# A change to a kernel

A Trainium2 kernel in raw Bass. Each change is traced through the code before it is run; then its result is given, and at the end why.

## The inputs

From the reference program:

~~~python
kernel_name = 'mk_perceiver_d2_seqx_r4_8c0ce6'
~~~

The reference program's inputs, by name, type and shape:

~~~text
x: float32 [2, 256, 256]
ctx_1024: float32 [2, 4096, 256]
mask_1x1xSxS2_ik1: int32 [1, 1, 256, 4096]
L0_xattn_wq: float32 [256, 256]
L0_xattn_wk: float32 [256, 256]
L0_xattn_wv: float32 [256, 256]
L0_xattn_wo: float32 [256, 256]
L0_xattn_rel_bias: float32 [32, 16]
L0_attn_W_in: float32 [256, 1024]
L0_attn_conv_w: float32 [512, 1, 4]
L0_attn_conv_b: float32 [512]
L0_attn_W_x: float32 [512, 33]
L0_attn_A_log: float32 [512, 16]
L0_attn_D_param: float32 [512]
L0_attn_W_out: float32 [512, 256]
L0_ffn_W_r: float32 [256, 256]
L0_ffn_W_k: float32 [256, 256]
L0_ffn_W_v: float32 [256, 256]
L0_ffn_mu_r: float32 [256]
L0_ffn_mu_k: float32 [256]
L1_xattn_Wq: float32 [256, 256]
L1_xattn_bq: float32 [256]
L1_xattn_Wk: float32 [256, 256]
L1_xattn_bk: float32 [256]
L1_xattn_Wv: float32 [256, 256]
L1_xattn_bv: float32 [256]
L1_xattn_Wo: float32 [256, 256]
L1_xattn_bo: float32 [256]
L1_attn_time_decay: float32 [256]
L1_attn_time_first: float32 [256]
L1_attn_key_w: float32 [256, 256]
L1_attn_value_w: float32 [256, 256]
L1_attn_recep_w: float32 [256, 256]
L1_attn_out_w: float32 [256, 256]
L1_ffn_w_gate: float32 [1024, 256]
L1_ffn_w_up: float32 [1024, 256]
L1_ffn_w_down: float32 [256, 1024]
~~~

## The kernel

This version passes the check below. Parts that the changes do not touch are left out, as marked.

~~~python
from contextlib import ExitStack
import numpy as np
import concourse.bass as bass
from concourse import mybir
F32 = mybir.dt.float32
BF16 = mybir.dt.bfloat16
I32 = mybir.dt.int32
ALU = mybir.AluOpType
ACT = mybir.ActivationFunctionType
AX = mybir.AxisListType
B, T, D = 2, 256, 256
S = 4096
H, DH = 16, 16
R = B * T
RT = R // 128
# ... lines 16 to 22 left out
VW = DH + 1
ROWS = 6 * DH
# ... lines 25 to 48 left out
def units_at(L, k, j, part):
    first = total(L, OWN if j >= OWN else 0, j) + sum(UNITS_AT[L][j][:part])
    first, k = (first, k + 2) if j >= OWN else (first + LEAD[L], k + 1)
    return [(k, first + m) for m in range(UNITS_AT[L][j][part] if k < STEPS else 0)]
# ... lines 53 to 61 left out
def build(nc, A, out):
    ctx = ExitStack()
    with ctx:
# ... lines 65 to 67 left out
        def sem(name):
            if name not in sems:
                sems[name] = ctx.enter_context(nc.semaphore(name))
            return sems[name]
        k_dram = [nc.dram_tensor(f"k_parts{L}", (H, 3 * DH, B * S), BF16, kind="Internal").ap() for L in range(2)]
        v_dram = [nc.dram_tensor(f"v_ones{L}", (NG, 128, B * NT * HG * VW), F32, kind="Internal").ap() for L in range(2)]
        q_dram = [nc.dram_tensor(f"q_parts{L}", (3, H * DH, R), BF16, kind="Internal").ap() for L in range(2)]
# ... lines 75 to 77 left out
        xnT = sb("xnT", [128, KC, R], F32)
# ... lines 79 to 85 left out
        stats = sb("stats", [128, RT, 6], F32)
        mv = sb("mv", [128, RT, 2], F32)
        vare = sb("vare", [128, RT], F32)
        nhalf = sb("nhalf", [128, RT], F32)
        rstd = sb("rstd", [128, RT], F32)
        mx = sb("mx", [128, 8, 8], F32)
        mneg = sb("mneg", [128, 8], F32)
        mres = sb("mres", [128, 8], F32)
        mparts = sb("mparts", [128, 3, 8], BF16)
        zr = sb("zr", [128, 64], F32)
        cols = sb("cols", [128, 64], F32)
        fsc = sb("fsc", [128, 48], F32)
        acoef = sb("acoef", [128, DC * NS], F32)
        Kz = [sb(f"Kz{b}", [128, HG, S], BF16) for b in range(B)]
        Tz = sb("Tz", [128, H * 3 * CH], BF16)
        Vz = sb("Vz", [128, B, NT * HG * VW], F32)
        Qz = sb("Qz", [128, H * R], BF16)
        Pz = sb("Pz", [128, 8960], F32)
        OT = sb("OT", [128, NG, R], F32)
        PS = ctx.enter_context(nc.psum_tensor("PS", [128, 8, 512], F32))
        K0, K1 = (Kz[b][:, :, :].rearrange("p h s -> p (h s)").bitcast(F32) for b in range(B))
        Vf = Vz[:, :, :].rearrange("p a b -> p (a b)")
        Qf = Qz[:, :].bitcast(F32)
        OTf = OT[:, :, :].rearrange("p g r -> p (g r)")
        junk = Pz[:, 8192:8960].bitcast(BF16).rearrange("p (a n) -> p a n", a=3)
        def probs(i):
            return Pz[:, 1024 * (i % 4):1024 * (i % 4) + 1024]
        def ctxb(s):
            return Pz[:, 1024 * s:1024 * s + 1024].rearrange("p (k s) -> p k s", k=KC)
        def kb(s, half, part):
            o = 2048 + 1536 * s + 256 * (3 * half + part)
            return Pz[:, o:o + 256].bitcast(BF16)
        def kres(half):
            return Pz[:, 5120 + 512 * half:5632 + 512 * half]
        def vb(s):
            return Pz[:, 6144 + 1088 * s:6144 + 1088 * s + 1088].rearrange("p (g w) -> p g w", g=NG)
        def tile3(zone, o, c, n):
            return zone[:, o:o + c * n].rearrange("p (c n) -> p c n", c=c)
        wk = [tile3(Vf, 0, KC, D), tile3(K0, 0, KC, D)]
        wv = [tile3(Vf, 512, KC, D), tile3(K0, 512, KC, D)]
        wq = [tile3(Vf, 1024, KC, D), tile3(Pz, 1536, KC, D)]
        win = tile3(K0, 1536, KC, 2 * DI)
        wx = tile3(K0, 3584, DC, 2 * NS + 1)
        wout = tile3(K0, 3716, DC, D)
        wr = tile3(Pz, 0, KC, D)
        wkey = tile3(Pz, 512, KC, D)
        wval = tile3(Pz, 1024, KC, D)
        relb = Vf[0:NB, 1600:1600 + H]
        onehot = Vf[0:NB, 1664:1664 + 2 * VEC]
        bvec = OTf[0:H, 128:128 + 2 * VEC]
        bpad = Vf[0:H, 2944:2944 + 128 + 2 * VEC]
        bias_rows = Tz[:, 4 * S:4 * S + 2 * HG * RW].bitcast(F32).rearrange("p (h n) -> p h n", n=RW)
        bias_cols = Tz[:, 4 * S + 2 * HG * RW:4 * S + 2 * HG * (RW + TW)].bitcast(F32).rearrange("p (h n) -> p h n", n=TW)
        bjunk = Pz[:, 8320:8320 + CH].bitcast(BF16).rearrange("p (a n) -> p a n", a=2)
        qf = [tile3(K1, 0, 2, R), tile3(Pz, 2048, 2, R)]
        qr = [tile3(K1, 1024, 2, R), tile3(Pz, 3072, 2, R)]
        qpart = [[tile3(z, o + 512 * a, 2, R // 2).bitcast(BF16) for a in range(3)] for z, o in ((K1, 2048), (Qf, 0))]
        bo_row = Pz[:, 8640:8896]
        maskall = Tz[:, 0:4 * S]
        masks = Tz[:, 0:2 * S].rearrange("p (t s) -> p t s", t=2)
        maskTs = Tz[:, 2 * S:4 * S].rearrange("p (i t) -> p i t", i=NT)
        gateq = Tz[:, 4 * S:4 * S + KC * FI].rearrange("p (k n) -> p k n", k=KC)
        upq = Tz[:, 4 * S + KC * FI:4 * S + 2 * KC * FI].rearrange("p (k n) -> p k n", k=KC)
        downq = Tz[:, 4 * S + 2 * KC * FI:4 * S + 2 * KC * FI + FC * D].rearrange("p (k n) -> p k n", k=FC)
        maski = [Pz[:, 4096 + 1024 * s:5120 + 1024 * s].bitcast(I32) for s in range(2)]
        XW = T + 3
        xin = K1[:, 0:DC * B * XW].rearrange("p (m b t) -> p m b t", m=DC, b=B)
        xc = tile3(K1, 2072, DC, R)
        uu = tile3(K1, 4120, DC, R)
        dt = K1[:, 6168:6680]
        abar = [PS[:, 2 + m_ % 2, :] for m_ in range(DC)]
        dbx = [tile3(Vf, 2048, DC, R), tile3(K1, 2072, DC, R)]
        res = tile3(Qf, 0, DC, R)
        Bc = [Qf[:, 2048:2560], Qf[:, 2560:3072]]
        tmp = Qf[:, 3072:3584]
        tmp2 = Qf[:, 3584:4096]
        hc = tile3(OTf, 0, DC, R)
        bcp = Tz[0:96, 24064:24576]
        bt32 = Pz[0:32, 8320:8576].bitcast(BF16)
        yg = tile3(K1, 0, DC, R)
        xcd = hc
        ysum = [PS[:, m_, :] for m_ in range(2)] + \
            [Tz[:, 4 * S + 1024 * m_:4 * S + 1024 * m_ + 1024].bitcast(F32) for m_ in range(2)]
        xr = tile3(Vf, 0, KC, R)
        xk = tile3(Vf, 1024, KC, R)
        rg = tile3(Vf, 2048, RT, D)
        ka = tile3(Qf, 0, KC, R)
        kq = tile3(Qf, 1024, KC, R)
        gated = tile3(Qf, 2048, RT, D)
        CB, CD, CW = 0, 4, 8
        CMR, CMK, CNR, CNK = 24, 26, 28, 30
        CBQ, CBK, CBV = 32, 34, 36
        CTD, CTF, CDP = 40, 42, 44
        def col(c):
            return cols[:, c:c + 1]
        block = ctx.enter_context(nc.Block())
        chain = [0]
        def mark(i_):
            chain[0] += 1
            i_.then_inc(sem("dve_chain"), 1)
        def settle(e):
            e.wait_ge(sem("dve_chain"), chain[0])
        def link(e, i_):
            mark(i_)
            settle(e)
        def kv_load(e, L, i, s):
            e.dma_start(ctxb(s), A["ctxT"][bass.ds(2 * i + s, 1)].rearrange("o p k s -> (o p) k s")).then_inc(sem(f"kv_ctx{s}"), 16)
        def kv_load_ahead(e, L, i, s):
            e.wait_ge(sem("kv_vps"), 2 * (2 * i + s + NCH * L + 1))
            kv_load(e, L, i + 1, s)
        def kv_store(e, L, i, s):
            c = 2 * i + s
            for half in range(2):
                e.wait_ge(sem(f"kv_lo{half}"), c + NCH * L + 2)
                for part in range(3):
                    dst = k_dram[L].rearrange("h (a d) s -> h a d s", a=3)[8 * half:8 * half + 8, part, :, bass.ds(c * CH, CH)]
                    e.dma_start(dst, kb(s, half, part)).then_inc(sem(f"kv_kstored{s}"), 16)
# ... lines 203 to 206 left out
        def kv_pe(e, L, i, s, between=None):
# ... lines 208 to 226 left out
        def kv_value_tile(s, half, st):
            t = 2 * half + st
            to = vb(s).rearrange("p g (t h w) -> p g t h w", t=4, w=VW)[:, :, t, :, 0:DH]
            return to, PS[:, 6, st * D:st * D + D].rearrange("p (g h d) -> p g h d", g=NG, d=DH)
        def kv_act_hi(e, L, i, s, half):
# ... lines 232 to 235 left out
            e.activation(kb(s, half, 0), PS[:, 4 + half, :], ACT.Identity,
                         bias=col(CBK + half) if L else 0.0).then_inc(sem(f"kv_hi{half}"), 1)
# ... lines 238 to 255 left out
        def kv_dve(e, L, i, s, between=None):
            c = 2 * i + s + NCH * L
            for half in range(2):
# ... lines 259 to 262 left out
                if L == 0:
                    e.tensor_tensor(kres(half), PS[:, 4 + half, :], kb(s, half, 0), ALU.subtract)\
                        .then_inc(sem(f"kv_res{half}"), 1)
                else:
                    e.scalar_tensor_tensor(out=kres(half), in0=PS[:, 4 + half, :], scalar=col(CBK + half),
                                           in1=kb(s, half, 0), op0=ALU.add, op1=ALU.subtract)\
# ... lines 269 to 279 left out
        def kv_pool(e, L, i, s):
            c = 2 * i + s + NCH * L
            for half in range(2):
                e.wait_ge(sem(f"kv_mid{half}"), c + 1)
                e.tensor_tensor(kb(s, half, 2), kres(half), kb(s, half, 1), ALU.subtract)\
                    .then_inc(sem(f"kv_lo{half}"), 1)
        def kv_begin(e, L):
            for s in range(2):
                v = vb(s).rearrange("p g (t w) -> p g t w", w=VW)
                for g in range(NG):
                    e.memset(v[:, g, :, DH:VW], 1.0).then_inc(sem("kv_ones"), 1)
            e.wait_ge(sem("kv_ones"), 2 * NG * (L + 1))
        def kv_credits(e):
            for half in range(2):
                e.sem_inc(sem(f"kv_res{half}"), 1)
                e.sem_inc(sem(f"kv_lo{half}"), 1)
            e.sem_inc(sem("kv_vcopied"), 2)
            for s in range(2):
                e.sem_inc(sem(f"kv_kstored{s}"), 96)
                e.sem_inc(sem(f"kv_vstored{s}"), 16)
        def ln_half(e, k, h):
            rows = (2 * h, 2 * h + 1)
            for r in rows:
                mark(e.bn_stats(stats[:, r, :], x[:, r, :]))
            settle(e)
            for r in rows:
                mark(e.bn_aggr(mv[:, r, :], stats[:, r, :]))
            settle(e)
            e.tensor_scalar(vare[:, 2 * h:2 * h + 2], mv[:, 2 * h:2 * h + 2, 1], EPS, None, ALU.add)\
                .then_inc(sem("ln_var"), 1)
        def ln_dve(e, k, transposed=True):
            for r in range(RT):
                if r % 2 == 0:
                    e.wait_ge(sem("ln_rstd"), 2 * k + r // 2 + 1)
                e.tensor_scalar(xn[:, r, :], x[:, r, :], mv[:, r, 0:1], rstd[:, r:r + 1], ALU.subtract, ALU.mult)\
                    .then_inc(sem("ln_norm"), 1)
            if transposed:
                e.wait_ge(sem("ln_tps"), 2 * k + 2)
                e.tensor_copy(xnT[:, 1, :], PS[:, 1, :]).then_inc(sem("ln_T"), 1)
        def ln_pool(e, k):
            for h in range(2):
                e.wait_ge(sem("ln_var"), 2 * k + h + 1)
                e.tensor_tensor(rstd[:, 2 * h:2 * h + 2], vare[:, 2 * h:2 * h + 2], nhalf[:, 2 * h:2 * h + 2], ALU.pow)\
                    .then_inc(sem("ln_rstd"), 1)
        def keep_busy(e, n, bank=6):
            for _ in range(n):
                e.matmul(PS[:, bank, :].rearrange("p (a n) -> p a n", n=128), identb[:, :],
                         identb[:, :].unsqueeze(1).broadcast_to([128, 4, 128]), start=True, stop=True,
                         skip_group_check=True)
        def ln_pe(e, k):
            for r in range(RT):
                e.wait_ge(sem("ln_norm"), RT * k + r + 1)
                for c in range(KC):
                    m = e.transpose(PS[:, c, r * 128:r * 128 + 128], xn[:, r, c * 128:c * 128 + 128], identf[:, :])
                    if r == RT - 1:
                        m.then_inc(sem("ln_tps"), 1)
            if k:
                keep_busy(e, 5)
        def ln_act(e, k):
            e.wait_ge(sem("ln_tps"), 2 * k + 1)
            e.activation(xnT[:, 0, :], PS[:, 0, :], ACT.Identity).then_inc(sem("ln_T"), 1)
        def q_pe(e, L, k):
            e.wait_ge(sem("ln_T"), 2 * (k + 1))
            e.wait_ge(sem(f"ld_wq{L}"), 16)
            for half in range(2):
                for c in range(KC):
# ... lines 346 to 373 stand in the diff
                e.dma_start(to, of).then_inc(sem(f"q_loaded{g}"), 16)
        UBANK = (4, 5, 7)
        def at_group(g, scale, more=0):
            return g[0] * scale + (g[1] * scale + more)
        def at_step(L, g, b, scale, more=0):
            return at_group(g, 2 * scale, (2 * NG * L + b) * scale + more)
        def at_load_keys(e, L, g, b, q):
            w = S // 4
            for rows in (3 * DH, 2 * DH, DH):
                r0 = {3: 0, 2: 3, 1: 5}[rows // DH] * DH
                src = k_dram[L][bass.ds(at_group(g, HG), HG), 0:rows, b * S + q * w:b * S + q * w + w]
                e.dma_start(Kz[b][r0:r0 + rows, :, q * w:q * w + w], src.rearrange("h r s -> r h s"))\
                    .then_inc(sem(f"at_k{b}{q}"), 16)
        def at_load_values(e, L, g, b, q):
            w = QT * HG * VW
            o = b * NT * HG * VW + q * w
            src = v_dram[L][bass.ds(at_group(g, 1), 1), :, o:o + w].rearrange("g p w -> (g p) w")
            e.dma_start(Vz[:, b, q * w:q * w + w], src).then_inc(sem(f"at_v{b}{q}"), 16)
        def at_load(e, L, g, b, also=None):
            for q in range(4):
                e.wait_ge(sem("at_pv"), at_step(L, g, b, NT, QT * (q + 1) + 4 - 2 * NT))
                at_load_keys(e, L, g, b, q)
                at_load_values(e, L, g, b, q)
                if also:
                    also(q)
        def unit_bank(L, k, u):
            return UBANK[bank_turn(L, UNITS * k + u) % 3]
        def rows_bank(L, k):
            return UBANK[(rows_before(L, k) + k) % 3]
        def at_count(L, k, scale, more=0):
            return (STEPS * L + k) * scale + more
        def at_pe_unit(e, L, k, u, bank=None):
            g, b = divmod(k, 2)
            q, hh, tt, c = unit(u)
            if u % (UNITS // 4) == 0:
                e.wait_ge(sem(f"at_k{b}{q}"), 48 * (NG * L + g + 1))
            if b == 0 and u == 0:
                e.wait_ge(sem(f"q_loaded{g}"), 6 * 16 * (L + 1))
            n = UNITS * k + u
            since = (n - DONE[L]) % UNITS if n >= UNITS + DONE[L] else UNITS
            if since == 2:
                e.wait_ge(sem("at_qrows"), at_count(L, k - 1, 2, 2))
            else:
                e.wait_ge(sem("at_seen"), at_count(L, k, UNITS, u + 1 + (since < 2)))
            o = (HG * g + hh) * R + b * T + tt * 128
            e.matmul(PS[:, unit_bank(L, k, u) if bank is None else bank, :], Qz[0:ROWS, o:o + 128],
                     Kz[b][0:ROWS, hh, c * CH:c * CH + CH], start=True, stop=True).then_inc(sem("at_unit"), 1)
        def at_pe_rows(e, L, k):
            e.wait_ge(sem("at_mparts"), at_count(L, k, 1, 1))
            e.wait_ge(sem("at_seen"), at_count(L, 0, UNITS, rows_before(L, k) + 1))
            for hh in range(HG):
                p0 = 96 - 32 * (hh // 2)
                for tt in range(2):
# ... lines 427 to 430 left out
        def at_pe_scores(e, L, k, i):
# ... lines 432 to 435 left out
            for hh in range(HG):
# ... lines 437 to 444 left out
                q = (HG * g + hh) * R + b * T
# ... lines 446 to 461 left out
        def at_pe_units(e, L, k, j, part):
            for kk, u in units_at(L, k, j, part):
                at_pe_unit(e, L, kk, u)
        def at_pe_step(e, L, k):
            for j in range(NT // 2):
                if j == ROWS_AT and k + 1 < STEPS:
                    at_pe_rows(e, L, k + 1)
                for part in range(2):
                    at_pe_units(e, L, k, j, part)
                    if j < NT // 2 - 1:
                        at_pe_scores(e, L, k, 2 * j + 2 + part)
                    elif k + 1 < STEPS:
                        at_pe_scores(e, L, k + 1, part)
# ... lines 475 to 477 left out
                for part in range(2):
                    at_pe_values(e, L, k, 2 * j + part)
        def at_dve_unit(e, L, k, u, bank=None):
# ... lines 481 to 487 left out
            if L == 0 and c == 0:
                o = RW - CH - 128 * (1 - tt)
                e.sem_inc(sem("at_turn"), 1)
                e.tensor_tensor_reduce(bjunk[:, u // 2 % 2, :], ps, bias_rows[:, hh, o:o + CH][:, ::-1], 1.0, LOWEST,
                                       ALU.add, ALU.max, to).then_inc(sem("at_seen"), 1)
            elif L == 0:
                e.tensor_reduce(to, ps, AX.X, ALU.max).then_inc(sem("at_seen"), 1)
            else:
                e.sem_inc(sem("at_turn"), 1)
                e.tensor_tensor_reduce(junk[:, u % 3, :], ps, masks[:, tt, c * CH:c * CH + CH], 1.0, LOWEST,
                                       ALU.add, ALU.max, to).then_inc(sem("at_seen"), 1)
        def at_dve_bias(e, k, i):
# ... lines 500 to 504 left out
            for half in range(2):
                ps = PS[:, 2 * (i % 2) + half, :].rearrange("p (h t) -> p h t", t=T)[:, :, t0:T]
                e.tensor_tensor(ps, ps, bias_cols[:, 2 * half:2 * half + 2, o:o + T - t0][:, :, ::-1], ALU.add)\
                    .then_inc(sem("at_biased"), 1)
        def at_dve_units(e, L, k, j, part):
            for kk, u in units_at(L, k, j, part):
                at_dve_unit(e, L, kk, u)
        def at_dve_step(e, L, k):
            for j in range(NT // 2):
                if j == OWN and k + 1 < STEPS:
                    at_dve_top(e, L, k + 1)
                for part in range(2):
                    at_dve_units(e, L, k, j, part)
                    if L == 0 and j == 0 and part == 0:
                        at_dve_bias(e, k, 2)
                    if L == 0 and j == NT // 2 - 1 and k + 1 < STEPS:
                        at_dve_bias(e, k + 1, part)
                at_dve_units(e, L, k, j, 2)
        def at_dve_top(e, L, k):
# ... lines 524 to 528 left out
            e.tensor_tensor(mres[:, :], mneg[:, :], mparts[:, 0, :], ALU.subtract).then_inc(sem("at_top"), 1)
# ... lines 530 to 532 left out
            e.tensor_tensor(mparts[:, 2, :], mres[:, :], mparts[:, 1, :], ALU.subtract)\
                .then_inc(sem("at_mparts"), 1)
        def at_act_rows(e, L, k):
            g, b = divmod(k, 2)
            e.wait_ge(sem("at_rows"), at_count(L, k, 1, 1))
            for m_ in range(2):
                p0 = 96 - 32 * m_
                o = (HG * g + 2 * m_) * R
                to = Qz[96:99, o:o + 2 * R].rearrange("p (h r) -> p h r", h=2)
# ... lines 542 to 655 left out
        FIN_PARTS = [(g, 0, R) for g in range(NG - 1)] + [(NG - 1, 0, T), (NG - 1, T, R)]
        FIN_ROWS = [(g, r) for g in range(NG) for r in range(RT) if (g, r) < (NG - 1, RT // 2)]
        zwide = Tz[:, 22528:22528 + 2 * R].bitcast(F32)
        def fin_pe_sums(e, L, n):
            g, lo, hi = FIN_PARTS[n]
            e.wait_ge(sem("at_ocopied"), at_count(L, 2 * g + 2 * hi // R, 1, 2))
            e.wait_ge(sem("fin_o"), len(FIN_PARTS) * L + n)
            for r in range((hi - lo) // 128):
                m = e.matmul(PS[:, 7, r * HG:r * HG + HG], OT[:, g, lo + r * 128:lo + r * 128 + 128], zsel[:, :],
                             start=True, stop=True)
            m.then_inc(sem("fin_z"), 1)
        def fin_pe_spread(e, L, n):
            g, lo, hi = FIN_PARTS[n]
            e.wait_ge(sem("fin_zwide"), len(FIN_PARTS) * L + n + 1)
            for r in range((hi - lo) // 128):
# ... lines 671 to 696 left out
        def fin_dve_part(e, L, n):
            g, lo, hi = FIN_PARTS[n]
            w = (hi - lo) // 32
            e.wait_ge(sem("fin_z"), len(FIN_PARTS) * L + n + 1)
            link(e, e.reciprocal(zr[:, 0:w], PS[:, 7, 0:w]))
            e.tensor_copy(zwide[:, 0:hi - lo].rearrange("p (a m) -> p a m", m=32),
# ... lines 703 to 706 left out
            o = OT[:, g, lo:hi]
            i_ = e.tensor_tensor(o, o, PS[:, 7, 0:hi - lo], ALU.mult)
            if L == 1:
                link(e, i_)
                i_ = e.tensor_scalar(o, o, col(CBV + g), None, ALU.add)
# ... lines 712 to 717 left out
        def fin_dve_add(e, L, rr):
            e.wait_ge(sem("fin_proj"), RT * L + 2 * rr + 2)
            xx = x[:, 2 * rr:2 * rr + 2, :]
            mark(e.tensor_tensor(xx, xx, PS[:, 4 + rr, :].rearrange("p (r d) -> p r d", r=2), ALU.add))
        def fin_dve(e, L):
            fin_dve_add(e, L, 0)
            fin_dve_part(e, L, 4)
            settle(e)
            ln_half(e, 1 + 3 * L, 0)
            fin_dve_add(e, L, 1)
            settle(e)
# ... lines 729 to 738 left out
        def proj_dve(e, name, k):
            for rr in range(RT // 2):
                e.wait_ge(sem("rows_proj"), PROJ[name] + 2 * rr + 2)
                xx = x[:, 2 * rr:2 * rr + 2, :]
                link(e, e.tensor_tensor(xx, xx, PS[:, 2 + rr, :].rearrange("p (r d) -> p r d", r=2), ALU.add))
# ... lines 744 to 855 left out
        def ssm_pool(e):
# ... lines 857 to 868 left out
            def slot(i, s, more=True):
# ... lines 870 to 873 left out
                e.tensor_tensor(ysum[3], ysum[3], hc[:, 3, :], ALU.add).then_inc(sem("ssm_hfree3"), 1)
# ... lines 875 to 878 left out
        def ssm_dve(e):
            e.wait_ge(sem("ssm_pad"), 1)
            for j in range(4):
                for m_ in range(DC):
                    src = xin[:, m_, :, j:j + T]
                    to = xc[:, m_, :].rearrange("p (b t) -> p b t", b=B)
                    if j == 0:
                        e.wait_ge(sem("ssm_xr"), m_ + 1)
                        e.tensor_scalar(to, src, col(CW + 4 * m_), col(CB + m_), ALU.mult, ALU.add)\
                            .then_inc(sem("ssm_conv"), 1)
                    else:
                        e.wait_ge(sem("ssm_conv"), DC * (j - 1) + m_ + 1)
                        e.scalar_tensor_tensor(out=to, in0=src, scalar=col(CW + 4 * m_ + j), in1=to,
                                               op0=ALU.mult, op1=ALU.add).then_inc(sem("ssm_conv"), 1)
            for m_ in range(DC):
                to, done = (xcd[:, m_, :], "ssm_xcd") if m_ < 2 else (ysum[m_], f"ssm_hfree{m_}")
                e.wait_ge(sem("ssm_xc"), m_ + 1)
                e.tensor_scalar(to, xc[:, m_, :], col(CD + m_), None, ALU.mult).then_inc(sem(done), 1)
# ... lines 897 to 900 left out
            link(e, e.tensor_tensor(bcr, PS[0:32, 3, :], bcp[0:32, :], ALU.subtract))
            e.tensor_copy(bcp[32:64, :], bcr).then_inc(sem("ssm_bcp"), 1)
            link(e, e.tensor_copy(bt32, bcr))
            e.tensor_tensor(bcp[64:96, :], bcr, bt32, ALU.subtract).then_inc(sem("ssm_bcp"), 1)
            e.wait_ge(sem("ssm_ln"), 1)
            e.scalar_tensor_tensor(out=dt, in0=PS[:, 2, :], scalar=0.0, in1=tmp, op0=ALU.max, op1=ALU.add)\
# ... lines 907 to 913 left out
            def scans(n, s):
                for m_ in range(DC):
                    e.wait_ge(sem("ssm_abar"), 4 * n + m_ + 1)
                    e.wait_ge(sem("ssm_bfree"), 4 * (n + 2) + m_ + 1)
                    e.tensor_tensor_scan(dbx[s][:, m_, :], abar[m_], dbx[s][:, m_, :], 0.0, ALU.mult, ALU.add)\
# ... lines 919 to 925 left out
            def slot(i, s, more=True):
# ... lines 927 to 930 left out
                e.tensor_tensor(ysum[2], ysum[2], hc[:, 2, :], ALU.add).then_inc(sem("ssm_hfree2"), 1)
# ... lines 932 to 947 left out
        def mix_dve(e):
            e.wait_ge(sem("ln_T"), 6)
            for c in range(KC):
                mark(e.tensor_scalar(xr[:, c, :], xnT[:, c, :], col(CMR + c), None, ALU.mult))
                mark(e.tensor_scalar(xk[:, c, :], xnT[:, c, :], col(CMK + c), None, ALU.mult))
            settle(e)
            for c in range(KC):
                for j, (to, mu) in enumerate(((xr, CNR), (xk, CNK))):
                    tb = to[:, c, :].rearrange("p (b t) -> p b t", b=B)
                    xb = xnT[:, c, :].rearrange("p (b t) -> p b t", b=B)
                    e.scalar_tensor_tensor(out=tb[:, :, 1:T], in0=xb[:, :, 0:T - 1], scalar=col(mu + c), in1=tb[:, :, 1:T],
                                           op0=ALU.mult, op1=ALU.add).then_inc(sem("mix_x"), 1)
# ... lines 960 to 962 left out
            for rr in range(RT // 2):
# ... lines 964 to 966 left out
                link(e, e.tensor_tensor(to, rg[:, 2 * rr:2 * rr + 2, :], PS[:, 2 + rr, :].rearrange("p (r d) -> p r d", r=2),
                                        ALU.mult))
                xx = x[:, 2 * rr:2 * rr + 2, :]
                link(e, e.tensor_tensor(xx, xx, to, ALU.add))
# ... lines 971 to 998 left out
        wval1 = tile3(K0, 0, KC, D)
        wrec1 = tile3(K0, 512, KC, D)
        wout1 = tile3(K0, 1024, KC, D)
        AW = T + 1
        e1, e2, e1b, e2b, rden = (tile3(K0, 1536 + 512 * j, KC, T) for j in range(5))
        pp = K0[:, 4096:4096 + KC * AW].rearrange("p (c t) -> p c t", c=KC)
        bb = K0[:, 4612:4612 + KC * AW].rearrange("p (c t) -> p c t", c=KC)
        ww = tile3(K0, 5128, KC, T)
        pmx = tile3(K0, 5640, KC, T)
        zeros = K0[:, 6152:6152 + T]
        dpb = tile3(K0, 6408, KC, T)
        den = tile3(K0, 6920, KC, T)
        aa = K1[:, 0:KC * B * AW].rearrange("p (c b t) -> p c b t", c=KC, b=B)
        rs = tile3(K1, 1032, KC, R)
        d1 = tile3(K1, 2056, KC, R)
        t1 = tile3(K1, 3080, KC, R)
        t2 = tile3(K1, 4104, KC, R)
# ... lines 1016 to 1019 left out
        def tm_dve_exponents(e, n):
            def step(i_):
                link(e, i_)
# ... lines 1023 to 1025 left out
            if n < KC:
# ... lines 1027 to 1029 left out
                step(e.tensor_scalar(dpb[:, c, :], zeros, col(CDP + c), None, ALU.add))
                step(e.tensor_tensor_scan(pp[:, c, 1:AW], dpb[:, c, :], zeros, pp[:, c, 0:1], ALU.add, ALU.add))
            else:
                k, c = divmod(n - KC, KC)
                ct, fa, fb_ = ((CTF, e1, e2), (CTD, e1b, e2b))[k]
                step(e.tensor_scalar(ww[:, c, :], pp[:, c, 0:T], col(ct + c), None, ALU.add))
                step(e.tensor_tensor(pmx[:, c, :], pp[:, c, 0:T], ww[:, c, :], ALU.max))
                step(e.tensor_tensor(fa[:, c, :], pp[:, c, 0:T], pmx[:, c, :], ALU.subtract))
                step(e.tensor_tensor(fb_[:, c, :], ww[:, c, :], pmx[:, c, :], ALU.subtract))
            if n == 3 * KC - 1:
                e.sem_inc(sem("tm_exponents"), 1)
        def tm_dve_decay(e):
            def step(i_):
                link(e, i_)
            e.wait_ge(sem("tm_factors"), 4)
            for c in range(KC):
                step(e.tensor_tensor_scan(bb[:, c, 1:AW], e1b[:, c, :], e2b[:, c, :], 0.0, ALU.mult, ALU.add))
                step(e.tensor_tensor(den[:, c, :], e1[:, c, :], bb[:, c, 0:T], ALU.mult))
                step(e.tensor_tensor(den[:, c, :], den[:, c, :], e2[:, c, :], ALU.add))
                step(e.tensor_scalar(den[:, c, :], den[:, c, :], 1e-6, None, ALU.add))
# ... lines 1050 to 1073 left out
        def tm_dve(e):
            link(e, e.memset(aa[:, :, :, 0:1], 0.0))
            def did(i_):
                mark(i_)
                return chain[0]
            def needs(n):
                e.wait_ge(sem("dve_chain"), n)
# ... lines 1081 to 1086 left out
            def scan(c, b):
                needs(made[c])
                return did(e.tensor_tensor_scan(aa[:, c, b, 1:AW], e1b[:, c, :], d1[:, c, b * T:b * T + T], 0.0,
                                                ALU.mult, ALU.add))
# ... lines 1091 to 1093 left out
            def with_own(c, n):
                needs(n)
                return did(e.tensor_tensor(t1[:, c, :], t1[:, c, :], t2[:, c, :], ALU.add))
# ... lines 1097 to 1121 left out
        def wq_pool(e):
            for j in range(3):
                e.wait_ge(sem("wq_scale"), j + 1)
                w = wst[j]
                e.tensor_scalar(w, w, wscale[:, j:j + 1], ROUND, ALU.mult, ALU.add).then_inc(sem("wq_round"), 1)
                e.wait_ge(sem("wq_round"), 2 * j + 1)
                e.tensor_scalar(w, w, -ROUND, 1.0, ALU.add, ALU.mult).then_inc(sem("wq_round"), 1)
# ... lines 1129 to 1137 left out
        def wq_dve(e, j):
            e.wait_ge(sem("wq_ps"), 3)
            e.tensor_scalar(wmean[:, j:j + 1], PS[:, 6, 256 + j:257 + j], 1.0 / (D * FI), EPS, ALU.mult, ALU.max)\
                .then_inc(sem("dve_chain"), 1)
            chain[0] += 1
            settle(e)
            e.reciprocal(wscale[:, j:j + 1], wmean[:, j:j + 1]).then_inc(sem("wq_scale"), 1)
        xa = tile3(K0, 0, RT, D)
# ... lines 1146 to 1150 left out
        hqT = [K1[:, 512 * j:512 * j + 512].bitcast(BF16).rearrange("p (k t) -> p k t", k=FC) for j in range(2)]
        y = tile3(Qf, 0, RT, D)
# ... lines 1153 to 1155 left out
        def ff_dve(e):
            def step(i_):
                link(e, i_)
# ... lines 1159 to 1165 left out
            for h in range(2):
                for r in (2 * h, 2 * h + 1):
                    mark(e.tensor_scalar(xa[:, r, :], xn[:, r, :], xrs[:, r:r + 1], ROUND, ALU.mult, ALU.add))
                settle(e)
# ... lines 1170 to 1185 left out
            def rounded(r):
# ... lines 1187 to 1190 left out
                step(e.tensor_scalar(ha, hf[r], hrs, ROUND, ALU.mult, ALU.add))
# ... lines 1192 to 1206 left out
        def ff_dve_out(e, r):
            s = r % 2
            e.wait_ge(sem("ff_down"), r + 1)
            e.scalar_tensor_tensor(out=y[:, r, :], in0=PS[:, 4 * s + 1, 0:D], scalar=dsc[:, r:r + 1], in1=x[:, r, :],
                                   op0=ALU.mult, op1=ALU.add).then_inc(sem("ff_y"), 1)
# ... lines 1212 to 1244 left out
                if r >= 2:
                    keep_busy(e, 4, 2)
                e.wait_ge(sem("ff_hqT"), r + 1)
                for c in range(FC):
                    m = e.matmul(PS[:, 4 * s + 1, 0:D], hqT[s][:, c, :], downq[:, c, :], start=(c == 0), stop=(c == FC - 1))
                m.then_inc(sem("ff_down"), 1)
            for r in range(RT):
                up(r)
            for r in range(RT):
                down(r)
        def ff_act(e):
            minus_round = col(51)
            table_of(e, ACT.Silu)
            for h in range(2):
                e.wait_ge(sem("ff_clip"), h + 1)
                e.activation(xq[:, 2 * h:2 * h + 2, :], xa[:, 2 * h:2 * h + 2, :], ACT.Identity, bias=minus_round)\
                    .then_inc(sem("ff_quant"), 1)
            def hidden(r):
                e.wait_ge(sem("ff_clip"), r + 3)
                if r >= 2:
                    e.wait_ge(sem("ff_htps"), r - 1)
                e.activation(hq[r % 2], ha, ACT.Identity, bias=minus_round).then_inc(sem("ff_quant"), 1)
            e.wait_ge(sem("ff_scales"), 1)
            def silu(r):
                s = r % 2
                e.wait_ge(sem("ff_gate"), r + 1)
                e.activation(hf[r], PS[:, 4 * s:4 * s + 2, :].rearrange("p a n -> p (a n)"), ACT.Silu,
                             scale=gsc[:, r:r + 1]).then_inc(sem("ff_silu"), 1)
            silu(0)
            silu(1)
            silu(2)
            hidden(0)
            silu(3)
            for r in range(RT):
                s = r % 2
                e.wait_ge(sem("ff_htps"), r + 1)
                if r >= 2:
                    e.wait_ge(sem("ff_down"), r - 1)
                e.activation(hqT[s].rearrange("p k t -> p (k t)"), PS[:, 4 * s, :].bitcast(BF16), ACT.Identity)\
                    .then_inc(sem("ff_hqT"), 1)
                if r + 1 < RT:
                    hidden(r + 1)
        @block.sync
        def _(sp):
            sp.dma_start(x[:, :, :], A["x"]).then_inc(sem("ld_x"), 16)
            kv_load(sp, 0, 0, 0)
            kv_load(sp, 0, 0, 1)
            for i in range(NCH // 2):
                for s in range(2):
                    if i < NCH // 2 - 1:
                        kv_load_ahead(sp, 0, i, s)
                    kv_store(sp, 0, i, s)
                    if (i, s) == (2, 0):
# ... lines 1298 to 1304 stand in the diff
                    q_load(sp, 0, 0)
                if i >= 2:
                    for s in range(2):
                        sp.wait_ge(sem(f"kv_kstored{s}"), 96 * i)
                    at_load_keys(sp, 0, (0, 0), (i - 2) // 4, (i - 2) % 4)
                if i == 6:
                    bias_load_cols(sp, (0, 0), first=True)
            for s in range(2):
                sp.wait_ge(sem(f"kv_kstored{s}"), 96 * 9)
                sp.wait_ge(sem(f"kv_vstored{s}"), 16 * 9)
            for q in range(2):
                at_load_values(sp, 0, (0, 0), 0, q)
                at_load_keys(sp, 0, (0, 0), 1, 2 + q)
            for b, q in ((0, 2), (0, 3), (1, 0), (1, 1), (1, 2), (1, 3)):
                at_load_values(sp, 0, (0, 0), b, q)
            for g in range(1, NG):
                q_load(sp, 0, g)
            at_load_all_and_masks(sp)
            sp.wait_ge(sem("at_pv"), NT * (2 * NG - 1) + 4)
            for name, to in (("wk1", wk[1]), ("wv1", wv[1]), ("win", win), ("wx", wx), ("wout", wout)):
                sp.dma_start(to, A[name]).then_inc(sem("ld_mid"), 16)
            sp.wait_ge(sem("at_ocopied"), 2 * NG + 2)
            kv_load(sp, 1, 0, 0)
            kv_load(sp, 1, 0, 1)
            sp.wait_ge(sem("fin_proj"), RT)
            for j in range(HG):
                sp.dma_start(wo_pad[32 * j:32 * j + DH, :, :], A["wo1"][j]).then_inc(sem("ld_wo1"), 16)
            with sp.Fori(0, 7) as i:
                for s in range(2):
                    kv_load_ahead(sp, 1, i, s)
                    kv_store(sp, 1, i, s)
            for s in range(2):
                kv_store(sp, 1, 7, s)
            for s in range(2):
                sp.wait_ge(sem(f"kv_kstored{s}"), 96 * 17)
                sp.wait_ge(sem(f"kv_vstored{s}"), 16 * 17)
            for name, to in (("wkey", wkey), ("wr", wr), ("wval", wval), ("bo", bo_row)):
                sp.dma_start(to, A[name]).then_inc(sem("ld_mix"), 16)
            sp.dma_start(wq[1], A["wq1"]).then_inc(sem("ld_wq1"), 16)
            sp.wait_ge(sem("rows_proj"), PROJ["ssm"] + RT)
            sp.wait_ge(sem("mask_done"), 16)
            for q in range(4):
# ... lines 1347 to 1354 stand in the diff
            for g in range(1, NG):
                q_load(sp, 1, g)
            for q in range(4):
                at_load_values(sp, 1, (0, 0), 1, q)
            at_load_all(sp)
            sp.wait_ge(sem("at_pv"), NT * (4 * NG - 1) + 4)
            for name, to in (("tm_val", wval1), ("tm_rec", wrec1), ("tm_out", wout1)):
                sp.dma_start(to, A[name]).then_inc(sem("ld_tm"), 16)
            for r in range(RT):
                sp.wait_ge(sem("ff_y"), r + 1)
                sp.dma_start(out[r], y[:, r, :]).then_inc(sem("stored"), 16)
            sp.wait_ge(sem("stored"), 16 * RT)
        @block.gpsimd
        def _(pool):
            kv_credits(pool)
            kv_begin(pool, 0)
            at_begin(pool)
            pool.memset(nhalf[:, :], -0.5).then_inc(sem("c_pool"), 1)
            pool.memset(onesf[:, :], 1.0).then_inc(sem("c_pool"), 1)
            pool.memset(wo_pad[:, :, :], 0.0).then_inc(sem("c_pool"), 1)
            pool.wait_ge(sem("c_pool"), 3)
            ln_pool(pool, 0)
            with pool.Fori(0, NCH // 2) as i:
                for s in range(2):
                    kv_pool(pool, 0, i, s)
            mask_pool(pool)
            pool.wait_ge(sem("at_ocopied"), 2 * NG + 2)
            kv_begin(pool, 1)
            ln_pool(pool, 1)
            ssm_pool(pool)
            ln_pool(pool, 2)
            ln_pool(pool, 3)
            wq_pool(pool)
            ln_pool(pool, 4)
            ln_pool(pool, 5)
        @block.scalar
        def _(act):
            act.dma_start(identf[:, :], A["ident"]).then_inc(sem("ld_ident"), 16)
            act.dma_start(wq[0], A["wq0"]).then_inc(sem("ld_wq0"), 16)
            act.dma_start(wk[0], A["wk0"]).then_inc(sem("ld_wkv0"), 16)
            act.dma_start(wv[0], A["wv0"]).then_inc(sem("ld_wkv0"), 16)
            act.dma_start(relb, A["rel_bias"]).then_inc(sem("ld_small"), 16)
            act.dma_start(onehot, A["onehot"]).then_inc(sem("ld_small"), 16)
            act.dma_start(OTf[:, 0:128], A["flip"]).then_inc(sem("ld_small"), 16)
            act.dma_start(cols[:, 0:46], A["cols"]).then_inc(sem("ld_small"), 16)
            act.dma_start(zsel[:, :], A["zsel"]).then_inc(sem("ld_small"), 16)
            act.dma_start(bcself[:, :], A["bcsel"]).then_inc(sem("ld_small"), 16)
            act.dma_start(acoef[:, :], A["alog"]).then_inc(sem("ld_small"), 16)
            act.wait_ge(sem("c_pool"), 3)
            for j in range(HG):
                act.dma_start(wo_pad[32 * j:32 * j + DH, :, :], A["wo0"][j]).then_inc(sem("ld_wo0"), 16)
            ln_act(act, 0)
# ... lines 1407 to 1413 stand in the diff
                    at_act_ones(act, s, i - 4)
            act.wait_ge(sem("ld_small"), 16 * 7)
            act.activation(acoef[:, :], acoef[:, :], ACT.Exp).then_inc(sem("c_exp"), 1)
            at_act(act, 0)
            ln_act(act, 1)
            ssm_act(act)
            ln_act(act, 2)
            mix_act(act)
            ln_act(act, 3)
            wq_act(act)
            at_act(act, 1)
            ln_act(act, 4)
            tm_act(act)
            ff_act(act)
        @block.vector
        def _(dve):
            mark(dve.memset(col(51), -ROUND))
            dve.wait_ge(sem("ld_ident"), 16)
            dve.tensor_copy(identb[:, :], identf[:, :]).then_inc(sem("c_identb"), 1)
            dve.wait_ge(sem("ld_x"), 16)
            ln_half(dve, 0, 0)
# ... lines 1435 to 1441 stand in the diff
            link(dve, dve.memset(bpad[:, 0:128], 0.0))
            dve.tensor_scalar(bpad[:, 128:128 + 2 * VEC], bvec, bvec[:, 0:1], None, ALU.subtract).then_inc(sem("bias_made"), 1)
            kv_dve(dve, 0, 1, 0)
            kv_dve(dve, 0, 1, 1)
            dve.wait_ge(sem("ld_small"), 16 * 7)
            dve.tensor_copy(bcsel[:, :], bcself[:, :]).then_inc(sem("c_dve"), 1)
            mark(dve.tensor_scalar(cols[:, CNR:CNR + 4], cols[:, CMR:CMR + 4], -1.0, 1.0, ALU.mult, ALU.add))
            link(dve, dve.tensor_scalar(cols[:, CDP:CDP + 2], cols[:, CTD:CTD + 2], 0.0, None, ALU.max))
            with dve.Fori(2, 4) as i:
                for s in range(2):
                    kv_dve(dve, 0, i, s)
            for i in range(4, 8):
                for s in range(2):
                    kv_dve(dve, 0, i, s, early_units(at_dve_unit, dve, i, s, (0, 2, 5, 6, 8)))
            dve.wait_ge(sem("c_exp"), 1)
            dve.tensor_scalar(acoef[:, :], acoef[:, :], -1.0, None, ALU.mult).then_inc(sem("c_dve"), 1)
            dve.wait_ge(sem("kv_vcopied"), 4 * NCH + 2)
            dve.memset(PS[:, 6, 0:T], 0.0).then_inc(sem("at_zero"), 1)
            at_dve(dve, 0)
            fin_dve_early(dve, 0)
            fin_dve(dve, 0)
            ln_dve(dve, 1)
            ssm_dve(dve)
# ... lines 1465 to 1471 stand in the diff
                mark(dve.tensor_tensor(x[:, r, :], x[:, r, :], bo_row, ALU.add))
            for j in range(3):
                wq_dve(dve, j)
            dve.wait_ge(sem("kv_vcopied"), 8 * NCH + 2)
            dve.memset(PS[:, 6, 0:T], 0.0).then_inc(sem("at_zero"), 1)
            at_dve(dve, 1)
            fin_dve_early(dve, 1)
            tm_dve_decay(dve)
            fin_dve(dve, 1)
            ln_dve(dve, 4)
            tm_dve(dve)
            ln_dve(dve, 5, transposed=False)
            ff_dve(dve)
        @block.tensor
        def _(pe):
            pe.wait_ge(sem("c_identb"), 1)
            ln_pe(pe, 0)
            q_pe(pe, 0, 0)
# ... lines 1490 to 1496 stand in the diff
                m = pe.matmul(PS[0:H, bank, 0:w], relb, onehot[:, c:c + w], start=True, stop=True)
            m.then_inc(sem("bias_ps"), 1)
            with pe.Fori(1, 4) as i:
                for s in range(2):
                    kv_pe(pe, 0, i, s)
            for i in range(4, 8):
                for s in range(2):
                    kv_pe(pe, 0, i, s, early_units(at_pe_unit, pe, i, s, (0, 2, 4, 6, 8)))
            pe.wait_ge(sem("at_zero"), 1)
            pe.wait_ge(sem("kv_res0"), NCH + 1)
            pe.wait_ge(sem("kv_res1"), NCH + 1)
            at_pe(pe, 0)
            fin_pe(pe, 0)
            ln_pe(pe, 1)
            ssm_pe(pe)
            ln_pe(pe, 2)
            mix_pe(pe)
            ln_pe(pe, 3)
            q_pe(pe, 1, 3)
            for j in range(3):
                wq_pe(pe, j)
            pe.wait_ge(sem("at_zero"), 2)
            pe.wait_ge(sem("mask_done"), 16)
            at_pe(pe, 1)
            fin_pe(pe, 1)
            ln_pe(pe, 4)
            tm_pe(pe)
            ff_pe(pe)
def bias_buckets():
    n = np.arange(VEC)
    rel = (3 * 128 - 1) - n
    nb = NB // 2
    exact = nb // 2
    rp = np.abs(rel)
    far = np.log(np.maximum(rp, 1).astype(np.float32) / np.float32(exact)) / np.float32(np.log(128 / exact))
    large = np.minimum(exact + (far * np.float32(nb - exact)).astype(np.int32), nb - 1)
    return (rel > 0) * nb + np.where(rp < exact, rp, large)
def kernel(**inputs):
    import numpy as _np
    import concourse.bacc as _bacc
    from concourse import mybir as _mybir
    from concourse.bass_utils import run_bass_kernel_spmd as _run
    a = {k: _np.asarray(v) for k, v in inputs.items()}
    def halves(w, n):
        return w.reshape(n, 128, -1).transpose(1, 0, 2)
    def column(v, n):
        return v.reshape(n, 128).T
    def padded_bv(v):
        o = _np.zeros((4, 32, NG), _np.float32)
        o[:, 0:DH, :] = v.reshape(NG, HG, DH).transpose(1, 2, 0)
        return o.reshape(128, NG)
    def heads(w):
        return w.reshape(NG, HG, DH, D).transpose(1, 2, 0, 3)
# ... lines 1550 to 1563 left out
    zsel[_np.arange(HG) * 32 + DH, _np.arange(HG)] = 1.0
# ... lines 1565 to 1599 left out
~~~

## The check

Each version is built for the chip and then run in the instruction-level simulator with its race detector on. The run must end, and the outputs must be finite and agree with the reference within bounds. A version can fail by a data race, a semaphore race, a deadlock, NaN or inf, wrong values, a read of memory that it has not written, or a refusal by the build. The simulator fills memory that was never written with NaN and refuses most reads of bytes that still belong to an earlier tile.

## Change 1, to the kernel above

~~~diff
--- before.py
+++ after.py
@@ -346,28 +346,28 @@
                     m = e.matmul(PS[:, 2 + half, :], wq[L][:, c, half * 128:half * 128 + 128], xnT[:, c, :],
                                  start=(c == 0), stop=(c == KC - 1))
                 m.then_inc(sem("q_ps"), 1)
-        def q_dve(e, L):
-            for half in range(2):
-                e.wait_ge(sem("q_ps"), 2 * L + half + 1)
-                if L == 0:
-                    mark(e.tensor_copy(qf[L][:, half, :], PS[:, 2 + half, :]))
-                else:
-                    mark(e.tensor_scalar(qf[L][:, half, :], PS[:, 2 + half, :], col(CBQ + half), float(DH) ** -0.5,
-                                         ALU.add, ALU.mult))
-            settle(e)
-            e.tensor_copy(qpart[L][0], qf[L]).then_inc(sem("q_part"), 1)
-            e.wait_ge(sem("q_part"), 3 * L + 1)
-            link(e, e.tensor_tensor(qr[L], qf[L], qpart[L][0], ALU.subtract))
-            e.tensor_copy(qpart[L][1], qr[L]).then_inc(sem("q_part"), 1)
-            e.wait_ge(sem("q_part"), 3 * L + 2)
-            e.tensor_tensor(qpart[L][2], qr[L], qpart[L][1], ALU.subtract).then_inc(sem("q_part"), 1)
-        def q_store(e, L):
+        def q_dve(e, L, half):
+            e.wait_ge(sem("q_ps"), 2 * L + half + 1)
+            f, r = qf[L][:, half, :], qr[L][:, half, :]
+            hi, mid, lo = (qpart[L][a][:, half, :] for a in range(3))
+            done = sem(f"q_part{half}")
+            if L == 0:
+                link(e, e.tensor_copy(f, PS[:, 2 + half, :]))
+            else:
+                link(e, e.tensor_scalar(f, PS[:, 2 + half, :], col(CBQ + half), float(DH) ** -0.5, ALU.add, ALU.mult))
+            e.tensor_copy(hi, f).then_inc(done, 1)
+            e.wait_ge(done, 3 * L + 1)
+            link(e, e.tensor_tensor(r, f, hi, ALU.subtract))
+            e.tensor_copy(mid, r).then_inc(done, 1)
+            e.wait_ge(done, 3 * L + 2)
+            e.tensor_tensor(lo, r, mid, ALU.subtract).then_inc(done, 1)
+        def q_store(e, L, half):
             for part in range(3):
-                e.wait_ge(sem("q_part"), 3 * L + part + 1)
-                e.dma_start(q_dram[L][part].rearrange("(h p) r -> p h r", h=2), qpart[L][part])\
-                    .then_inc(sem("q_stored"), 16)
+                e.wait_ge(sem(f"q_part{half}"), 3 * L + part + 1)
+                e.dma_start(q_dram[L][part, 128 * half:128 * half + 128, :], qpart[L][part][:, half, :])\
+                    .then_inc(sem(f"q_stored{half}"), 16)
         def q_load(e, L, g):
-            e.wait_ge(sem("q_stored"), 3 * 16 * (L + 1))
+            e.wait_ge(sem(f"q_stored{g // 2}"), 3 * 16 * (L + 1))
             for rows, part in enumerate([0, 0, 0, 1, 1, 2]):
                 to = Qz[DH * rows:DH * rows + DH, HG * R * g:HG * R * g + HG * R].rearrange("p (h r) -> p h r", h=HG)
                 of = q_dram[L][part, HG * DH * g:HG * DH * g + HG * DH, :].rearrange("(h d) r -> d h r", d=DH)
@@ -1298,7 +1298,8 @@
                         sp.wait_ge(sem("bias_stored"), 16)
                         bias_load_rows(sp, (0, 0), first=True)
                 if i == 0:
-                    q_store(sp, 0)
+                    for half in range(2):
+                        q_store(sp, 0, half)
                 if i == 1:
                     sp.wait_ge(sem("bias_made"), 1)
                     sp.dma_start(bias_dram, bpad).then_inc(sem("bias_stored"), 16)
@@ -1347,8 +1348,9 @@
                 at_load_keys(sp, 1, (0, 0), 0, q)
             for j in range(3):
                 wq_load(sp, j)
-            q_store(sp, 1)
+            q_store(sp, 1, 0)
             q_load(sp, 1, 0)
+            q_store(sp, 1, 1)
             for q in range(4):
                 at_load_values(sp, 1, (0, 0), 0, q)
                 at_load_keys(sp, 1, (0, 0), 1, q)
@@ -1407,7 +1409,8 @@
             with act.Fori(0, 4) as i:
                 for s in range(2):
                     kv_act(act, i, s)
-            act.wait_ge(sem("q_stored"), 3 * 16)
+            for half in range(2):
+                act.wait_ge(sem(f"q_stored{half}"), 3 * 16)
             for i in range(4, 8):
                 for s in range(2):
                     kv_act(act, i, s)
@@ -1435,7 +1438,8 @@
             ln_half(dve, 0, 1)
             ln_dve(dve, 0)
             kv_dve(dve, 0, 0, 0)
-            q_dve(dve, 0)
+            for half in range(2):
+                q_dve(dve, 0, half)
             kv_dve(dve, 0, 0, 1)
             dve.wait_ge(sem("bias_ps"), 1)
             link(dve, dve.tensor_copy(bvec, PS[0:H, 0:3, :].rearrange("p a n -> p (a n)")[:, 0:2 * VEC]))
@@ -1465,7 +1469,8 @@
             ln_dve(dve, 2)
             mix_dve(dve)
             ln_dve(dve, 3)
-            q_dve(dve, 1)
+            for half in range(2):
+                q_dve(dve, 1, half)
             dve.wait_ge(sem("ln_norm"), 4 * RT)
             dve.wait_ge(sem("ld_mix"), 16 * 4)
             for r in range(RT):
@@ -1490,7 +1495,8 @@
             pe.wait_ge(sem("ld_wkv0"), 32)
             kv_pe(pe, 0, 0, 0)
             kv_pe(pe, 0, 0, 1)
-            pe.wait_ge(sem("q_part"), 1)
+            pe.wait_ge(sem("q_part0"), 1)
+            pe.wait_ge(sem("q_part1"), 1)
             pe.wait_ge(sem("ld_small"), 16 * 7)
             for bank, c in enumerate(range(0, 2 * VEC, 512)):
                 w = min(512, 2 * VEC - c)
~~~

### Trace

Step 1. The diff in order.
- Hunk 1: `q_dve` takes one `half`. It works on `qf[L][:, half, :]`, `qr[L][:, half, :]` and `qpart[L][a][:, half, :]`, reads `PS[:, 2 + half, :]`, and increments `q_part{half}`. `q_store` takes a `half`, writes 128 rows of `q_dram[L][part]` and increments `q_stored{half}`. `q_load` waits on `q_stored{g // 2}`.
- Hunk 2: SP in layer 0, at i == 0, stores both halves.
- Hunk 3: SP in layer 1 has the order `q_store(sp, 1, 0)`, `q_load(sp, 1, 0)`, `q_store(sp, 1, 1)`.
- Hunk 4: ACT waits for both `q_stored` semaphores at 48 before its chunks i = 4 to 7.
- Hunks 5 and 6: DVE calls `q_dve` for half 0 and then half 1, in layers 0 and 1.
- Hunk 7: PE waits `q_part0` and `q_part1` at 1.

Step 2. Shapes and dtypes. `qpart[L][a]` is `tile3(z, o + 512 * a, 2, R // 2).bitcast(BF16)`, so it is [128, 2, 512] in BF16, and each half is [128, 512]. `f` and `r` are [128, 512] F32, and the PSUM operand is one 512-word bank. `q_dram[L][part, 128*half:128*half+128, :]` is [128, 512]. The old view `(h p) r -> p h r` put row 128*h + p at partition p of half h, which is the same mapping. With 16 heads of 16 rows, and `HG` implied as 4 by the four-part key rows and `RW`-style slices, group g reads rows 64g to 64g+63. Groups 0 and 1 then lie in half 0 and groups 2 and 3 in half 1, matching `g // 2`. All operands are ordinary for VectorE.

Step 3. Counts. Each call of `q_dve` adds 3 to `q_part{half}`. The inner waits are 3L+1 and 3L+2, so 1 and 2 for layer 0, and 4 and 5 for layer 1. Each is met by the increment just before it, with three left over from layer 0. `q_store` waits 3L + part + 1, at most 6, which is the total. Each store call adds 48 to `q_stored{half}`, and `q_load` waits 48 and then 96, which is every increment issued so far. The layer-1 DMAs start only after `q_part{half}` reaches 4, so no partial count stands in for another. No count here hangs.

Step 4. Same-engine order inside `q_dve`. The Trainium skill warns (VectorE: DVE Perf Modes) that program order on DVE does not make a read after write safe. Here `link` settles `f` before `hi` reads it. `e.wait_ge(done, 3 * L + 1)` covers `hi` before the subtract, `link` covers `r`, and `3 * L + 2` covers `mid`. The chain within a half is closed by those four waits.

Step 5. PE after hunk 7. It writes banks from 0 upward with `PS[0:H, bank, 0:w]`, so banks 2 and 3 must have been read by DVE. `q_part0` at 1 comes from `tensor_copy(hi, f)`, issued after the linked read of bank 2, and `q_part1` gives the same for bank 3. Both reads are ordered before the bias matmuls.

Step 6. Layer 0, reuse of K1. `qpart[0]` is K1 words 2048 to 3583. Loads of keys for b = 1 write Kz[1], which is K1, from SP at i = 6. Did SP lose its wait for half 1? `q_load(sp, 0, 0)` now waits only for `q_stored0`. But ACT waits for both `q_stored` semaphores before its chunks of i = 4. SP's `kv_store` at i = 6 waits `kv_lo{half}` at c + 2 with c = 12, and that value depends through `kv_res` and the ACT `kv_hi` copy on ACT having passed those waits. So the DMA reads of half 1 precede the K1 write, by way of the ACT loop in hunk 4.

Step 7. Layer 0, `q_load` against `qpart[0]`. The load writes Qz, while the parts are in K1. These are different tensors, so there is no conflict in layer 0.

Step 8. Layer 1, where the parts live. The list is `for z, o in ((K1, 2048), (Qf, 0))`, so `qpart[1]` is in Qf, and `Qf = Qz[:, :].bitcast(F32)`. In words:
- `qpart[1][0]`: 0 to 511, with half 0 at 0 to 255 and half 1 at 256 to 511.
- `qpart[1][1]`: 512 to 1023, with half 1 at 768 to 1023.
- `qpart[1][2]`: 1024 to 1535, with half 1 at 1280 to 1535.

Step 9. What `q_load(sp, 1, 0)` writes. `to = Qz[DH * rows:DH * rows + DH, HG * R * g:HG * R * g + HG * R]` at g = 0 is BF16 columns 0 to 2047, which are Qf words 0 to 1023, on partitions 0 to 95 over the six values of `rows`. That covers half 1 of `qpart[1][0]` (words 256 to 511) and half 1 of `qpart[1][1]` (768 to 1023).

Step 10. Is anything holding the load until half 1 has been stored? Its one wait is `q_stored0` at 96, which follows from `q_part0` reaching 6 and the three half-0 stores. Formerly `wait_ge(sem("q_stored"), 3 * 16 * (L + 1))` counted DMAs that carried both halves. Now SP issues `q_store(sp, 1, 1)` after the load, so no half-1 DMA read has even been issued when the load starts. DVE's half 1 begins with its `q_ps` wait and never waits for `q_loaded0` or anything from SP. So:
- DVE's `e.tensor_copy(hi, f)` and `e.tensor_copy(mid, r)` for half 1 write the bytes that the load DMA writes, with no order between them.
- DVE's subtracts also read `hi` and `mid` there.
- The half-1 store DMAs read the same bytes. `q_store` waits only `q_part1`, not `q_loaded0`. Being on one SP queue gives no order, since the Trainium skill (DMA: Bandwidth & Descriptors) says only the completion semaphore orders one DMA behind another.

The overlap is in SBUF bytes, real on 96 partitions, on every schedule.

Step 11. Effects behind it. If the load lands before the store reads, heads 8 to 15 receive q values of group 0, giving finite wrong results in groups 2 and 3. That depends on timing and comes after the unordered access itself.

Step 12. Remaining hunks. In layer 1, `qf[1]` and `qr[1]` are Pz words 2048 to 4095, disjoint by half. After them DVE continues with `ln_norm` and `ld_mix` as before. Groups 1 to 3 load after `q_store(sp, 1, 1)` is issued. Group 1 writes words 1024 to 2047 and waits only `q_stored0`, so it too can overrun half 1 of `qpart[1][2]` at words 1280 to 1535 while its store reads. This is a second unordered pair of the same kind.

Step 13. Weighing. Layer 0 holds and all counts are met, so the run should reach layer 1's q section. There the group-0 load into Qz meets DVE writes and store reads of the half-1 parts with no wait between them. The race detector is expected to report this before any output is compared. Wrong values would be second.

Verdict before the run: it fails with a data race (chance of passing: 3 in 100).

### Result

The version failed with a data race.

~~~text
RaceCondition: Single-core race (core 0)
WRITE(Qz) without proper synchronization with prior op READ(Qz) which is DVE instruction #1060, but this WRITE is only synchronized with DVE instructions through #1057. The current op is SDMA packets on HWDGE queue of SP (qSPDynamicHW) engines 0,1,2,3,4,5,6,7,8,9,10,11,12,13,14,15 (#472 on engine 0).
Prior Instruction I-6345 : DVE TensorTensor wait:S[q_part1]>=4 out=[dt.float32@Pz_set+3584:[[8960, 128], [1, 512]]] in=[dt.float32@Pz_set+2560:[[8960, 128], [1, 512]], dt.bfloat16@Qz_set+512:[[8192, 128], [1, 512]]] op=AluOpType.subtract  update:S[dve_chain]++1
Current Instruction I-776 :  SP DMACopy wait:S[q_stored0]>=96 out=[dt.bfloat16@Qz_set:[[8192, 16], [512, 4], [1, 512]]] in=[dt.bfloat16@q_parts1_set:[[512, 16], [8192, 4], [1, 512]]] queue=qSPDynamicHW mode=Copy oob_is_err=True cce_op=AluOpType.bypass single_packet=False ant_dge_precooked=True  update:S[q_loaded0]+=16
~~~

## Trying a fix

Step 10 found it: DMA I-776 (#472), waiting only q_stored0>=96, writes Qz column 512 that DVE I-6345 (#1060) reads. Step 12's group-1 pair matches. Moving layer 1's parts to Qf words 2048 to 3583 clears both early loads; group 2 waits both halves' stores.

~~~diff
--- before.py
+++ after.py
@@ -140,5 +140,5 @@
         qf = [tile3(K1, 0, 2, R), tile3(Pz, 2048, 2, R)]
         qr = [tile3(K1, 1024, 2, R), tile3(Pz, 3072, 2, R)]
-        qpart = [[tile3(z, o + 512 * a, 2, R // 2).bitcast(BF16) for a in range(3)] for z, o in ((K1, 2048), (Qf, 0))]
+        qpart = [[tile3(z, o + 512 * a, 2, R // 2).bitcast(BF16) for a in range(3)] for z, o in ((K1, 2048), (Qf, 2048))]
         bo_row = Pz[:, 8640:8896]
         maskall = Tz[:, 0:4 * S]
~~~

Groups 0 and 1 load words 0 to 2047, now disjoint from the parts. Before group 2, SP has waited q_stored0 and q_stored1 at 96. The end, 3584, fits in 4096 words and no count changes. The new risk is an earlier user of words 2048 to 3583, such as Bc, tmp or gated; those likely finish before layer 1's q_ps, so a pass is likely. Chance of passing: 86 in 100.

The patched version passed the check.

The run confirms that the new place of layer 1's parts ends the race; the patched version was not run on a chip. It cures the fault, adds no wait and keeps group 0's early load. It gives up nothing of the change. That group 1's load raced is argued from the code; no run reported it. That earlier users of words 2048 to 3583 were done was a guess resting on left-out lines, which the pass supports.

## Why change 1 failed

A wait on the semaphore of the half that is made first does not cover the half made after it. Nothing else orders the load with DVE's half 1; the code and the message both show this. Before the change the load waited for the joint `q_stored` at 96, which needed the stores of both halves.

A chip could be harmed too, depending on timing: `q_store(sp, 1, 1)` is issued after the load, and nothing keeps the load's writes behind the store's reads, so a store can send overwritten q parts.

The trace in hindsight. The forecast before the run was right. Steps 8 to 10 decided it.

Step 11 is false in "heads 8 to 15 receive q values of group 0": the load covers partitions 0 to 95, so heads 8 to 13.

Step 5 is false in "banks 2 and 3 must have been read": `bvec` comes from `PS[0:H, 0:3, :]`, so the bias matmuls use banks 0 to 2 and only bank 2 matters.

Step 2 guessed `HG` as 4; the message's `[512, 4]` confirms it. Its ground, "four-part key rows", is false: the key rows have six parts, as `ROWS = 6 * DH` shows. Step 6 rested partly on waits in left-out lines of `kv_dve`. The group 1 overrun of step 12 was not reported. The patched version lacks it: the parts now lie under groups 2 and 3, whose loads wait for `q_stored1` after SP has already waited for `q_stored0`.

To carry over. When one completion semaphore is split per half so that a load can start early, check whether the load's destination aliases the other half's staging buffer, whose compute and stores the narrower wait no longer covers.
